# A change to a kernel

A Trainium2 kernel in raw Bass. Each change is traced through the code before it is run; then its result is given, and at the end why.

## The inputs

From the reference program:

~~~python
kernel_name = 'mk_seq_postln_d1_jaxref_r8_bbc902'
_drawn_inputs = setup_inputs
def setup_inputs(seed: int=0):
    np.random.seed(seed)
    _w = jnp.asarray
    def _L0_attn_setup():
        import jax, jax.numpy as jnp
        import numpy as np
        B, N, D = (4, 256, 128)
        H, HD = (16, 64)
        MAX_SEQ = 512
        INNER = H * HD
        def _rope_tables(n, head_dim):
            inv_freq = 1.0 / 10000.0 ** (jnp.arange(0, head_dim, 2, dtype=jnp.float32) / head_dim)
            pos = jnp.arange(n, dtype=jnp.float32)
            ang = pos[:, None] * inv_freq[None, :]
            return (jnp.sin(ang), jnp.cos(ang))
        key = jax.random.key(seed)
        ks = jax.random.split(key, 5)
        s = 0.02
        return {'x': jax.random.normal(ks[0], (B, N, D), dtype=jnp.float32), 'ln_gamma': jnp.ones((D,), jnp.float32), 'ln_beta': jnp.zeros((D,), jnp.float32), 'w_qkv': jax.random.normal(ks[1], (D, 3 * INNER), dtype=jnp.float32) * s, 'w_out': jax.random.normal(ks[2], (INNER, D), dtype=jnp.float32) * s, 'b_out': jnp.zeros((D,), jnp.float32)}
    _L0_attn_in = _L0_attn_setup()
    def _L0_ffn_setup():
        import jax, jax.numpy as jnp
        import numpy as np
        TOPK = 4
        key = jax.random.key(seed)
        ks = jax.random.split(key, 9)
        B, T, D = (4, 256, 128)
        E, H = (32, 128)
        HS = H * TOPK
        s = lambda k, shape, fan: jax.random.normal(k, shape, dtype=jnp.float32) / np.sqrt(fan)
        return {'x': jax.random.normal(ks[0], (B, T, D), dtype=jnp.float32), 'router_w': s(ks[1], (E, D), D), 'router_bias': jnp.zeros((E,), dtype=jnp.float32), 'gate_w': s(ks[2], (E, H, D), D), 'up_w': s(ks[3], (E, H, D), D), 'down_w': s(ks[4], (E, D, H), H), 'sgate_w': s(ks[5], (HS, D), D), 'sup_w': s(ks[6], (HS, D), D), 'sdown_w': s(ks[7], (D, HS), HS)}
    _L0_ffn_in = _L0_ffn_setup()
    _d = {'L0_attn_x': _L0_attn_in['x'], 'L0_attn_ln_gamma': _L0_attn_in['ln_gamma'], 'L0_attn_ln_beta': _L0_attn_in['ln_beta'], 'L0_attn_w_qkv': _L0_attn_in['w_qkv'], 'L0_attn_w_out': _L0_attn_in['w_out'], 'L0_attn_b_out': _L0_attn_in['b_out'], 'L0_ffn_router_w': _L0_ffn_in['router_w'], 'L0_ffn_router_bias': _L0_ffn_in['router_bias'], 'L0_ffn_gate_w': _L0_ffn_in['gate_w'], 'L0_ffn_up_w': _L0_ffn_in['up_w'], 'L0_ffn_down_w': _L0_ffn_in['down_w'], 'L0_ffn_sgate_w': _L0_ffn_in['sgate_w'], 'L0_ffn_sup_w': _L0_ffn_in['sup_w'], 'L0_ffn_sdown_w': _L0_ffn_in['sdown_w']}
    _x0 = _d['L0_attn_x']
    _d['L0_attn_x'] = jax.random.normal(jax.random.fold_in(jax.random.key(seed), 1), (4, 512, 128), dtype=_x0.dtype)
    del _x0
    return _d
def setup_inputs(seed=0):
    import zlib
    import numpy as np
    out = dict(_drawn_inputs(seed))
    spreads = {'L0_attn_ln_gamma': (1.0, 0.2),
     'L0_attn_ln_beta': (0.0, 0.1),
     'L0_attn_b_out': (0.0, 0.1),
     'L0_ffn_router_bias': (0.0, 0.1)}
    factors = {}
    for name, (base, spread) in spreads.items():
        noise = np.random.default_rng([zlib.crc32(name.encode()), seed]).standard_normal(out[name].shape)
        drawn = base * np.exp(spread * noise) if base else spread * noise
        out[name] = jnp.asarray(drawn.astype(out[name].dtype))
    for name, factor in factors.items():
        out[name] = (out[name] * factor).astype(out[name].dtype)
    return out
~~~

## The kernel

This version passes the check below. Parts that the changes do not touch are left out, as marked.

~~~python
from contextlib import ExitStack
import numpy as np
import concourse.bass as bass
from concourse import mybir
F32 = mybir.dt.float32
F32R = mybir.dt.float32r
ALU = mybir.AluOpType
ACT = mybir.ActivationFunctionType
AX_X = mybir.AxisListType.X
P = 128
BATCH, SEQ, D = 4, 512, 128
HEADS, HEAD_DIM = 16, 64
TILES = SEQ // P
PAIRS = HEADS // 2
HEAD_SLOTS = BATCH * HEADS
EXPERTS, HIDDEN, TOP_K = 32, 128, 4
SHARED = 4
BLOCKS = EXPERTS + SHARED
ITEMS = BLOCKS * BATCH
EPS = 1e-5
HALF = HEAD_DIM // 2
def positive(eng, sem, value):
    if not isinstance(value, int) or value > 0:
        eng.wait_ge(sem, value)
def run_slots(eng, slot, total, early, late):
    turns = total // 8
    for n in range(-early, 8):
        slot(n // 8, n % 8, lambda k, n=n: 0 <= n + k < total)
    with eng.Fori(1, turns - 1) as h:
        for r in range(8):
            slot(h, r, lambda k: True)
    for n in range(total - 8, total + late):
        slot(n // 8, n % 8, lambda k, n=n: 0 <= n + k < total)
def layer_program(nc, x, gamma, beta, wqkv, wout, bout, rope, router_w, router_b, ffn_w, out):
    with ExitStack() as ctx:
        def sb(name, shape, dt=F32):
            return ctx.enter_context(nc.sbuf_tensor(name, shape, dt))
        def sem(name):
            return ctx.enter_context(nc.semaphore(name))
        psum = ctx.enter_context(nc.psum_tensor("psum", [P, 8, 512], F32))
# ... lines 41 to 58 left out
        wqkv_raw = sb("wqkv_raw", [P, 3, P])
        wqkv_hi = sb("wqkv_hi", [P, 3, P], F32R)
        wqkv_lo = sb("wqkv_lo", [P, 3, P], F32R)
        wout_raw = sb("wout_raw", [P, 2, D])
        wout_hi = sb("wout_hi", [P, 2, D], F32R)
        wout_lo = sb("wout_lo", [P, 2, D], F32R)
        qk_flat = sb("qk_flat", [P, 2, SEQ])
        qk_swap = sb("qk_swap", [P, 2, SEQ])
        qk_hi = sb("qk_hi", [P, 2, SEQ], F32R)
        qk_lo = sb("qk_lo", [P, 2, SEQ], F32R)
        stacks = sb("stacks", [P, 2, 2, 3, SEQ], F32R)
        v_flat = sb("v_flat", [P, SEQ])
# ... lines 71 to 73 left out
        inv_sum = sb("inv_sum", [P, 4, TILES])
        probs = sb("probs", [P, 4, TILES, SEQ])
# ... lines 76 to 81 left out
        SENT = EXPERTS + 4
# ... lines 83 to 94 left out
        hidden_w = probs[:, 2, 0:2, :]
        hidden_hi = probsT_hi[:, 0:2, :]
# ... lines 97 to 112 left out
        resid_done = sem("resid_done")
        out_done = sem("out_done")
        wqkv_in = sem("wqkv_in")
        wout_in = sem("wout_in")
        wq_staged = [sem(f"wqkv_staged{m}") for m in range(3)]
        wo_staged = sem("wo_staged")
        wq_step = sem("wq_step")
        q_projected, k_projected, v_projected = sem("q_projected"), sem("k_projected"), sem("v_projected")
        q_flat_done, k_flat_done, v_flat_done = sem("q_flat_done"), sem("k_flat_done"), sem("v_flat_done")
        swapped = [sem("q_swapped"), sem("k_swapped")]
        rope_step = sem("rope_step")
        rotated = [sem("q_rotated"), sem("k_rotated")]
        stacked = [sem("q_stacked"), sem("k_stacked")]
        v_turned = sem("v_turned")
        v_hi_done, v_lo_done = sem("v_hi_done"), sem("v_lo_done")
        scored = sem("scored")
        maxed = sem("maxed")
        exped = sem("exped")
        inverted = sem("inverted")
        normalised = sem("normalised")
# ... lines 133 to 153 left out
        hidden_w_done = sem("hidden_w_done")
        hidden_hi_done, hidden_lo_done = sem("hidden_hi_done"), sem("hidden_lo_done")
        downed = sem("downed")
# ... lines 157 to 159 left out
        CONSTS = 16 * 7
        block = ctx.enter_context(nc.Block())
        def tiles_of(b):
            return slice(TILES * b, TILES * (b + 1))
        @block.sync
        def _(sp):
            for b in range(BATCH):
                sp.dma_start(x_tok[:, tiles_of(b), :], x_dram[:, b, :, :]).then_inc(x_in[b], 16)
                if b == 0:
                    sp.dma_start(wqkv_raw[:], wqkv[:, 0, :, :]).then_inc(wqkv_in, 16)
                    sp.dma_start(wout_raw[:], wout[:, 0, :, :]).then_inc(wout_in, 16)
            sp.dma_start(gamma_c[:], gamma).then_inc(consts_in, 16)
            sp.dma_start(beta_c[:], beta).then_inc(consts_in, 16)
            sp.dma_start(rope_sb[:], rope).then_inc(consts_in, 16)
            sp.dma_start(bout_row[:], bout).then_inc(consts_in, 16)
            sp.dma_start(rbias_row[:], router_b).then_inc(consts_in, 16)
            sp.dma_start(router_sb[:], router_w).then_inc(consts_in, 16)
            sp.dma_start(ffn_raw[:], ffn_w[:, 0:2, :, :]).then_inc(consts_in, 16)
            def value(v):
                if not isinstance(v, int):
                    sp.compute_val(v)
                return v
            def wait_all(*waits):
                for s, v in [(s, value(v)) for s, v in waits]:
                    positive(sp, s, v)
            def swap(m, done, w):
                wait_all((done, w + 1), (rotated[m], w))
                for piece in range(4):
                    src = HALF * piece
                    dst = HALF * (piece ^ 1)
                    sp.dma_start(qk_swap[dst:dst + HALF, m, :], qk_flat[src:src + HALF, m, :])\
                        .then_inc(swapped[m], 16)
            def stack(m, w, buf):
                wait_all((rotated[m], w + 1), (scored, 8 * w - 8))
                for s in range(2):
                    rows = slice(HEAD_DIM * s, HEAD_DIM * (s + 1))
                    top, low = slice(0, HEAD_DIM), slice(HEAD_DIM, P)
                    moves = [(stacks[top, buf, s, m, :], qk_hi), (stacks[low, buf, s, m, :], qk_lo)]
                    if m == 1:
                        moves += [(stacks[top, buf, s, 2, :], qk_lo), (stacks[low, buf, s, 2, :], qk_hi)]
                    for dst, src in moves:
                        sp.dma_start(dst.bitcast(F32), src[rows, m, :].bitcast(F32)).then_inc(stacked[m], 16)
            def slot(h, r, live):
                if r % 2 == 1 and live(3):
                    swap(0, q_flat_done, 4 * h + (r + 3) // 2)
                if r % 2 == 0 and live(2):
                    w, buf = 4 * h + (r + 2) // 2, (r + 2) // 2 % 2
                    swap(1, k_flat_done, w)
                    stack(0, w, buf)
                    stack(1, w, buf)
                if r == 0 and live(8):
                    nxt = value(h + 1)
                    for m in range(3):
                        sp.wait_ge(wq_staged[m], nxt)
                    sp.dma_start(wqkv_raw[:], wqkv[:, bass.ds(nxt, 1), :, :].rearrange("p a m n -> p (a m) n"))\
                        .then_inc(wqkv_in, 16)
                if r == 5 and live(0) and live(3):
                    nxt = value(h + 1)
                    sp.wait_ge(wo_staged, nxt)
                    sp.dma_start(wout_raw[:], wout[:, bass.ds(nxt, 1), :, :].rearrange("p a m n -> p (a m) n"))\
                        .then_inc(wout_in, 16)
            run_slots(sp, slot, HEAD_SLOTS, 3, 3)
            for par in range(2):
                sp.wait_ge(ffn_staged, par + 1)
                sp.dma_start(ffn_raw[:, par, :, :], ffn_w[:, 2 + par, :, :]).then_inc(ffn_in[par], 16)
            with sp.Fori(1, BLOCKS // 2 - 1) as h:
                for par in range(2):
                    block_no, count = value(2 * h + (2 + par)), value(2 * h + (par + 1))
                    sp.wait_ge(ffn_staged, count)
                    sp.dma_start(ffn_raw[:, par, :, :],
                                 ffn_w[:, bass.ds(block_no, 1), :, :].rearrange("p a m n -> p (a m) n"))\
                        .then_inc(ffn_in[par], 16)
            for b in range(BATCH):
                sp.wait_ge(normed, 2 * BATCH + b + 1)
                sp.dma_start(out_dram[:, b, :, :], sum_tok[:, tiles_of(b), :]).then_inc(out_done, 16)
            sp.wait_ge(out_done, 16 * BATCH)
        @block.tensor
        def _(pe):
            def three(dst, w_hi, w_lo, m_hi, m_lo, start=True, stop=True):
                nc.tensor.matmul(dst, w_lo, m_hi, start=start, stop=False)
                nc.tensor.matmul(dst, w_hi, m_lo, start=False, stop=False)
                return nc.tensor.matmul(dst, w_hi, m_hi, start=False, stop=stop)
            def turn_normed(norm):
                for b in range(BATCH):
                    pe.wait_ge(normed, BATCH * norm + b + 1)
                    for i in range(TILES):
                        mm = nc.tensor.transpose(psum[:, b, i * P:(i + 1) * P], sum_tok[:, TILES * b + i, :], ident[:])
                    mm.then_inc(norm_turned, 1)
            def turn_back(b):
                for i in range(TILES):
                    mm = nc.tensor.transpose(psum[:, 4 + b, i * P:(i + 1) * P], yT[:, b, i * P:(i + 1) * P], ident[:])
                mm.then_inc(back_turned, 1)
# ... lines 252 to 254 left out
            def slot(h, r, live):
                t = 8 * h + r
                for q in range(TILES):
                    c = 4 * t + q
                    if live(-2):
                        if q == 0:
                            pe.wait_ge(normalised, t - 1)
                        positive(pe, probsT_lo_done, c - 8 - 1)
                        for i in range(TILES):
                            mm = nc.tensor.transpose(psum[:, 2 + q % 2, i * P:(i + 1) * P],
                                                     probs[:, (r - 2) % 4, i, q * P:(q + 1) * P], ident[:])
                        mm.then_inc(probs_turned, 1)
                    if live(0):
                        if q == 0 and r % 2 == 0:
                            w = 4 * h + r // 2
                            pe.wait_ge(stacked[0], 64 * w + 64)
                            pe.wait_ge(stacked[1], 128 * w + 128)
                        positive(pe, exped, c - 1)
                        st = stacks[:, r // 2 % 2, r % 2]
# ... lines 274 to 278 left out
                    if live(-back):
                        j, rr = (q + 2) % 4, (r - back) % 8
                        pe.wait_ge(probsT_lo_done, c - 10 + 1)
                        if j == 0:
                            positive(pe, headT_lo_done, t - back - 1)
                            pair = 4 * h + (r - back) // 2
                            pe.wait_ge(v_lo_done, pair + 1)
                        lhs = v_parts[:, rr // 2, rr % 2, j, :]
                        dst = psum[:, 4 + rr % 2, :]
                        nc.tensor.matmul(dst, lhs, probsT_lo[:, j, :], start=(j == 0), stop=False)
                        nc.tensor.matmul(dst, lhs, probsT_hi[:, j, :], start=False, stop=(j == 3))\
                            .then_inc(mixed, 1)
                    if r % 2 == 1 and live(3):
                        b = (r + 3) // 2 % 4
                        w = 4 * h + (r + 3) // 2
                        if q == 1:
                            positive(pe, v_lo_done, w)
                            pe.wait_ge(wq_staged[0], h + 1 + (r + 3) // 8)
                            three(psum[:, 6, :], wqkv_hi[:, 0, :], wqkv_lo[:, 0, :], xT_hi[:, b, :],
                                  xT_lo[:, b, :]).then_inc(q_projected, 1)
                        if q == 3:
                            pe.wait_ge(q_flat_done, w + 1)
                            pe.wait_ge(wq_staged[1], h + 1 + (r + 3) // 8)
                            three(psum[:, 6, :], wqkv_hi[:, 1, :], wqkv_lo[:, 1, :], xT_hi[:, b, :],
                                  xT_lo[:, b, :]).then_inc(k_projected, 1)
                    if r % 2 == 0 and live(2):
                        b = (r + 2) // 2 % 4
                        w = 4 * h + (r + 2) // 2
                        if q == 1:
                            pe.wait_ge(k_flat_done, w + 1)
                            pe.wait_ge(wq_staged[2], h + 1 + (r + 2) // 8)
                            three(psum[:, 6, :], wqkv_hi[:, 2, :], wqkv_lo[:, 2, :], xT_hi[:, b, :],
                                  xT_lo[:, b, :]).then_inc(v_projected, 1)
                        if q == 3:
                            pe.wait_ge(v_flat_done, w + 1)
                            for i in range(TILES):
                                mm = nc.tensor.transpose(psum[:, 6, i * P:(i + 1) * P],
                                                         v_flat[:, i * P:(i + 1) * P], ident[:])
                            mm.then_inc(v_turned, 1)
                    if q == 3 and live(-3):
                        s = (r - 3) % 2
                        pe.wait_ge(headT_lo_done, t - 3 + 1)
                        pe.wait_ge(wo_staged, h + 1 + (r - 3) // 8)
                        if s == 0:
                            pe.wait_ge(y_added, BATCH + 4 * h + (r - 3) // 2)
                        three(psum[:, 7, :], wout_hi[:, s, :], wout_lo[:, s, :], headT_hi[:, s, :],
                              headT_lo[:, s, :], start=(s == 0), stop=(s == 1)).then_inc(head_projected, 1)
            run_slots(pe, slot, HEAD_SLOTS, 3, 3)
            pe.wait_ge(y_added, BATCH + HEAD_SLOTS // 2)
            for b in range(BATCH):
                turn_back(b)
            turn_normed(1)
            pe.wait_ge(summed, BATCH)
            pe.wait_ge(xT_done, 2 * BATCH)
# ... lines 333 to 340 left out
            for b in range(BATCH):
# ... lines 342 to 344 left out
                mm.then_inc(weights_turned, 1)
            def ffn_slot(h, r, live):
                k, par, b = 8 * h + r, r // 4, r % 4
                if live(0):
                    if b == 0:
                        pe.wait_ge(ffn_staged, 2 * h + par + 1)
                    positive(pe, silu_done, k)
                    three(psum[:, 4, :], ffn_hi[:, par, 0, :], ffn_lo[:, par, 0, :], xT_hi[:, b, :],
                          xT_lo[:, b, :]).then_inc(gated, 1)
                    positive(pe, hidden_done, k)
                    three(psum[:, 5, :], ffn_hi[:, par, 1, :], ffn_lo[:, par, 1, :], xT_hi[:, b, :],
                          xT_lo[:, b, :]).then_inc(upped, 1)
                    if isinstance(k, int) and k < BATCH:
                        pe.wait_ge(weightsT_done, BATCH)
                    positive(pe, hidden_w_done, k)
                    nc.tensor.matmul(psum[:, 6, :], pick_wide[:, par, :], weightsT[:, b, :],
                                     start=True, stop=True).then_inc(spread, 1)
                if live(-2):
                    r2 = (r - 2) % 8
                    par2, b2 = r2 // 4, r2 % 4
                    first = isinstance(k, int) and k - 2 < BATCH
                    last = isinstance(k, int) and k - 2 >= ITEMS - BATCH
                    pe.wait_ge(hidden_lo_done, k - 2 + 1)
                    three(psum[:, b2, :], ffn_hi[:, par2, 2, :], ffn_lo[:, par2, 2, :], hidden_hi[:, r2 % 2, :],
                          hidden_lo[:, r2 % 2, :], start=first, stop=last).then_inc(downed, 1)
            run_slots(pe, ffn_slot, ITEMS, 0, 2)
            pe.wait_ge(hidden_w_done, ITEMS)
            for b in range(BATCH):
                pe.wait_ge(ffn_y_out, b + 1)
                turn_back(b)
        @block.scalar
        def _(act):
            def norm_std(norm):
                for b in range(BATCH):
                    act.wait_ge(var_done, BATCH * norm + b + 1)
                    if norm == 0 and b == 0:
                        act.wait_ge(eps_set, 1)
                    nc.scalar.activation(std[:, tiles_of(b), :], mean_var[:, tiles_of(b), 1:2], ACT.Sqrt,
                                         bias=eps_c[:, 0:1]).then_inc(std_done, 1)
            def high_parts(norm):
                for b in range(BATCH):
                    act.wait_ge(xT_done, BATCH * norm + b + 1)
                    nc.scalar.activation(xT_hi[:, b, :], xT[:, b, :], ACT.Copy).then_inc(xT_hi_done, 1)
            norm_std(0)
            high_parts(0)
            def slot(h, r, live):
                t = 8 * h + r
                for q in range(TILES):
                    c = 4 * t + q
                    if live(-2):
                        act.wait_ge(probs_turned, c - 8 + 1)
                        positive(act, mixed, c - 8 - 3)
                        nc.scalar.activation(probsT_hi[:, q, :], psum[:, 2 + q % 2, :], ACT.Copy)\
                            .then_inc(probsT_hi_done, 1)
                    if live(0):
                        act.wait_ge(maxed, c + 1)
                        if q == 0:
                            positive(act, probs_turned, 4 * t - 12)
                        nc.scalar.activation(probs[:, r % 4, q, :], psum[:, q % 2, :], ACT.Exp,
                                             bias=neg_max[:, r % 4, q:q + 1],
                                             accum_out=row_sum[:, r % 4, q:q + 1]).then_inc(exped, 1)
                    if q == 1 and live(-3):
                        act.wait_ge(mixed, 4 * t - 8)
                        positive(act, head_projected, t - 3 - 1)
                        nc.scalar.activation(headT_hi[:, (r - 3) % 2, :], psum[:, 4 + (r - 3) % 2, :], ACT.Copy)\
                            .then_inc(headT_hi_done, 1)
                    if r % 2 == 1 and q == 2 and live(3):
                        w = 4 * h + (r + 3) // 2
                        act.wait_ge(q_projected, w + 1)
                        positive(act, rotated[0], w)
                        nc.scalar.activation(qk_flat[:, 0, :], psum[:, 6, :], ACT.Copy).then_inc(q_flat_done, 1)
                    if r % 2 == 0 and live(2):
                        w = 4 * h + (r + 2) // 2
                        if q == 0:
                            act.wait_ge(k_projected, w + 1)
                            positive(act, rotated[1], w)
                            nc.scalar.activation(qk_flat[:, 1, :], psum[:, 6, :], ACT.Copy)\
                                .then_inc(k_flat_done, 1)
                        if q == 2:
                            act.wait_ge(v_projected, w + 1)
                            positive(act, v_turned, w)
                            nc.scalar.activation(v_flat[:], psum[:, 6, :], ACT.Copy).then_inc(v_flat_done, 1)
                    if r % 2 == 1 and q == 0 and live(1):
                        w, buf = 4 * h + (r + 1) // 2, (r + 1) // 2 % 4
                        act.wait_ge(v_turned, w + 1)
                        positive(act, mixed, 8 * w - 24)
                        nc.scalar.activation(
                            v_parts[:, buf, :, :, 0:HEAD_DIM].rearrange("p s i d -> p i s d"),
                            psum[:, 6, :].rearrange("p (i s d) -> p i s d", i=TILES, s=2),
                            ACT.Copy).then_inc(v_hi_done, 1)
            run_slots(act, slot, HEAD_SLOTS, 3, 3)
            norm_std(1)
            for b in range(BATCH):
                act.wait_ge(norm_turned, BATCH + b + 1)
                nc.scalar.activation(xT[:, b, :], psum[:, b, :], ACT.Copy).then_inc(xT_done, 1)
            high_parts(1)
            act.wait_ge(r_step, 3)
            nc.scalar.activation(scores_r[:, :, 0:EXPERTS], logits[:], ACT.Exp).then_inc(r_exp, 1)
            for b in range(BATCH):
                act.wait_ge(weights_turned, b + 1)
                nc.scalar.activation(weightsT[:, b, :], psum[:, b, :], ACT.Copy).then_inc(weightsT_copied, 1)
            def ffn_slot(h, r, live):
                if live(0):
                    k = 8 * h + r
                    act.wait_ge(gated, k + 1)
                    positive(act, hidden_done, k - 1)
                    nc.scalar.activation(silu[:, r % 2, :], psum[:, 4, :], ACT.Silu).then_inc(silu_done, 1)
                    act.wait_ge(hidden_w_done, k + 1)
                    positive(act, downed, k - 1)
                    nc.scalar.activation(hidden_hi[:, r % 2, :], hidden_w[:, r % 2, :], ACT.Copy)\
                        .then_inc(hidden_hi_done, 1)
            run_slots(act, ffn_slot, ITEMS, 0, 0)
            for b in range(BATCH):
                act.wait_ge(downed, ITEMS - BATCH + b + 1)
                nc.scalar.activation(yT[:, b, :], psum[:, b, :], ACT.Copy).then_inc(ffn_y_out, 1)
            norm_std(2)
        @block.vector
        def _(dve):
            def norm_stats(norm, b):
                for n in range(TILES * b, TILES * (b + 1)):
                    ins = nc.vector.bn_stats(stats[:, n, :], (x_tok if norm == 0 else sum_tok)[:, n, :])
                ins.then_inc(stats_done, 1)
                dve.wait_ge(stats_done, BATCH * norm + b + 1)
                for n in range(TILES * b, TILES * (b + 1)):
                    ins = nc.vector.bn_aggr(mean_var[:, n, :], stats[:, n, :])
                ins.then_inc(var_done, 1)
            def norm_apply(norm, b):
                dve.wait_ge(std_done, BATCH * norm + b + 1)
                nc.vector.reciprocal(std[:, tiles_of(b), :], std[:, tiles_of(b), :]).then_inc(rstd_done, 1)
                dve.wait_ge(rstd_done, BATCH * norm + b + 1)
                for n in range(TILES * b, TILES * (b + 1)):
                    ins = nc.vector.tensor_scalar(sum_tok[:, n, :], (x_tok if norm == 0 else sum_tok)[:, n, :],
                                                  mean_var[:, n, 0:1], std[:, n, :], ALU.subtract, ALU.mult)
                ins.then_inc(normed, 1)
            def add_back(norm, b):
                dve.wait_ge(back_turned, BATCH * (norm - 1) + b + 1)
                nc.vector.tensor_tensor(sum_tok[:, tiles_of(b), :],
                                        psum[:, 4 + b, :].rearrange("p (i d) -> p i d", i=TILES),
                                        x_tok[:, tiles_of(b), :], ALU.add).then_inc(summed, 1)
                dve.wait_ge(summed, BATCH * (norm - 1) + b + 1)
            nc.vector.memset(eps_c[:], EPS).then_inc(eps_set, 1)
# ... lines 486 to 491 left out
            for b in range(BATCH):
                dve.wait_ge(norm_turned, b + 1)
                nc.vector.tensor_scalar(xT[:, b, :], psum[:, b, :], gamma_c[:, 0:1], beta_c[:, 0:1],
                                        ALU.mult, ALU.add).then_inc(xT_done, 1)
            for b in range(BATCH):
                dve.wait_ge(xT_hi_done, b + 1)
# ... lines 498 to 501 left out
            def slot(h, r, live):
                t = 8 * h + r
                for q in range(TILES):
                    c = 4 * t + q
                    if live(0):
                        dve.wait_ge(scored, c + 1)
                        if q == 0:
                            positive(dve, exped, 4 * t - 12)
                        nc.vector.tensor_reduce(neg_max[:, r % 4, q:q + 1], psum[:, q % 2, :], AX_X, ALU.max,
                                                negate=True).then_inc(maxed, 1)
                    if live(-2):
                        dve.wait_ge(probsT_hi_done, c - 8 + 1)
                        nc.vector.tensor_tensor(probsT_lo[:, q, :], psum[:, 2 + q % 2, :],
                                                probsT_hi[:, q, :].bitcast(F32), ALU.subtract)\
                            .then_inc(probsT_lo_done, 1)
                    if q == 0 and live(-1):
                        dve.wait_ge(exped, 4 * t)
                        positive(dve, normalised, t - 4)
                        nc.vector.reciprocal(inv_sum[:, (r - 1) % 4, :], row_sum[:, (r - 1) % 4, :])\
                            .then_inc(inverted, 1)
                    if q == 0 and r % 2 == 1 and live(1):
                        w, buf = 4 * h + (r + 1) // 2, (r + 1) // 2 % 4
                        dve.wait_ge(v_hi_done, w + 1)
                        for s in range(2):
                            ins = nc.vector.tensor_tensor(
                                v_parts[:, buf, s, :, HEAD_DIM:P],
                                psum[:, 6, :].rearrange("p (i s d) -> p i s d", i=TILES, s=2)[:, :, s, :],
                                v_parts[:, buf, s, :, 0:HEAD_DIM].bitcast(F32), ALU.subtract)
                        ins.then_inc(v_lo_done, 1)
                    if q == 2 and live(-3):
                        dve.wait_ge(headT_hi_done, t - 3 + 1)
                        nc.vector.tensor_tensor(headT_lo[:, (r - 3) % 2, :], psum[:, 4 + (r - 3) % 2, :],
                                                headT_hi[:, (r - 3) % 2, :].bitcast(F32), ALU.subtract)\
                            .then_inc(headT_lo_done, 1)
                    if q == 3 and r % 2 == 0 and live(-3):
                        w, b = 4 * h + (r - 3) // 2, (r - 3) // 2 % 4
                        dve.wait_ge(head_projected, 2 * w + 2)
                        dve.wait_ge(y_added, w + 1)
                        nc.vector.tensor_tensor(yT[:, b, :], psum[:, 7, :], yT[:, b, :], ALU.add)\
                            .then_inc(y_added, 1)
            run_slots(dve, slot, HEAD_SLOTS, 3, 3)
            dve.wait_ge(resid_done, 1)
            for b in range(BATCH):
                add_back(1, b)
                norm_stats(1, b)
            for b in range(BATCH):
                norm_apply(1, b)
# ... lines 549 to 553 left out
            def chain(ins):
                step[0] += 1
                ins.then_inc(r_step, 1)
                dve.wait_ge(r_step, step[0])
            def wide(v):
                return v.rearrange("p (n a) -> p n a", a=1).broadcast_to([P, 16, EXPERTS])
# ... lines 560 to 593 left out
            def ffn_slot(h, r, live):
                k = 8 * h + r
                if live(0):
                    dve.wait_ge(silu_done, k + 1)
                    dve.wait_ge(upped, k + 1)
                    nc.vector.tensor_tensor(hidden[:, r % 2, :], psum[:, 5, :], silu[:, r % 2, :], ALU.mult)\
                        .then_inc(hidden_done, 1)
                    dve.wait_ge(spread, k + 1)
                    dve.wait_ge(hidden_done, k + 1)
                    positive(dve, hidden_lo_done, k - 1)
                    nc.vector.tensor_tensor(hidden_w[:, r % 2, :], psum[:, 6, :], hidden[:, r % 2, :], ALU.mult)\
                        .then_inc(hidden_w_done, 1)
# ... lines 606 to 612 left out
        def _(pool):
            nc.gpsimd.memset(ident[:], 0.0).then_inc(ident_step, 1)
            pool.wait_ge(ident_step, 1)
            nc.gpsimd.affine_select(out=ident[:], in_=ident[:], compare_op=ALU.not_equal, fill=1.0, base=0,
                                    pattern=[[-1, P]], channel_multiplier=1).then_inc(ident_step, 1)
            picks = [0]
            def pick_chain(ins):
                picks[0] += 1
                ins.then_inc(pick_step, 1)
                pool.wait_ge(pick_step, picks[0])
            pick_chain(nc.gpsimd.memset(pick[:], 0.0))
            for first in (0, EXPERTS):
# ... lines 625 to 627 left out
            pick_chain(nc.gpsimd.affine_select(out=pick[:, EXPERTS:BLOCKS], in_=pick[:, EXPERTS:BLOCKS],
                                               compare_op=ALU.not_equal, fill=1.0, base=-2 * EXPERTS,
                                               pattern=[[0, SHARED]], channel_multiplier=1))
            nc.gpsimd.memset(scores_r[:, :, EXPERTS:SENT], -1.0).then_inc(r_sent, 1)
            pick_chain(nc.gpsimd.memset(ones_c[:], 1.0))
            rope_n, wq_n, ffn_n = [0], [0], [0]
            def split(hi, lo, raw, step, base, beside=None):
                one = ones_c[:, 0:1]
                if len(raw.shape) == 3:
                    one = one.rearrange("p (a b) -> p a b", a=1)
                nc.gpsimd.tensor_tensor(hi, raw, one.broadcast_to(list(raw.shape)), ALU.mult).then_inc(step, 1)
                if beside:
                    beside()
                pool.wait_ge(step, base + 1)
                return nc.gpsimd.tensor_tensor(lo, raw, hi.bitcast(F32), ALU.subtract)
            def stage_qkv(m, n):
                pool.wait_ge(wqkv_in, 16 * n + 16)
                used = (q_projected, k_projected, v_projected)[m]
                positive(pool, used, 4 * n)
                split(wqkv_hi[:, m, :], wqkv_lo[:, m, :], wqkv_raw[:, m, :], wq_step, 4 * n + m)\
                    .then_inc(wq_staged[m], 1)
            def stage_out(n):
                pool.wait_ge(wout_in, 16 * n + 16)
                positive(pool, head_projected, 8 * n)
                split(wout_hi[:], wout_lo[:], wout_raw[:], wq_step, 4 * n + 3).then_inc(wo_staged, 1)
            def rotate(m, w):
                done = (q_flat_done, k_flat_done)[m]
                pool.wait_ge(done, w + 1)
                pool.wait_ge(swapped[m], 64 * w + 64)
                base = 6 * w + 3 * m
                nc.gpsimd.tensor_tensor(qk_flat[:, m, :], qk_flat[:, m, :], rope_sb[:, m, 0, :], ALU.mult)
                nc.gpsimd.tensor_tensor(qk_swap[:, m, :], qk_swap[:, m, :], rope_sb[:, m, 1, :], ALU.mult)\
                    .then_inc(rope_step, 2)
                pool.wait_ge(rope_step, base + 2)
                positive(pool, stacked[m], (64 + 64 * m) * w)
                nc.gpsimd.tensor_tensor(qk_hi[:, m, :], qk_flat[:, m, :], qk_swap[:, m, :], ALU.add)
                nc.gpsimd.tensor_tensor(qk_flat[:, m, :], qk_flat[:, m, :], qk_swap[:, m, :], ALU.add)\
                    .then_inc(rope_step, 1)
                pool.wait_ge(rope_step, base + 3)
                nc.gpsimd.tensor_tensor(qk_lo[:, m, :], qk_flat[:, m, :], qk_hi[:, m, :].bitcast(F32),
                                        ALU.subtract).then_inc(rotated[m], 1)
            for m in range(3):
                stage_qkv(m, 0)
            stage_out(0)
            pool.wait_ge(consts_in, CONSTS)
            def slot(h, r, live):
                t = 8 * h + r
                if live(-1):
                    pool.wait_ge(inverted, t)
                    buf = (r - 1) % 4
                    nc.gpsimd.tensor_tensor(probs[:, buf, :, :], probs[:, buf, :, :],
                                            inv_sum[:, buf, :].rearrange("p (i a) -> p i a", a=1)
                                            .broadcast_to([P, TILES, SEQ]), ALU.mult).then_inc(normalised, 1)
                if r % 2 == 0 and live(2):
                    w = 4 * h + (r + 2) // 2
                    rotate(0, w)
                    rotate(1, w)
                if r == 4 and live(8 - 4):
                    stage_qkv(0, h + 1)
                    stage_qkv(1, h + 1)
                    stage_qkv(2, h + 1)
                if r == 3 and live(0) and (not isinstance(h, int) or h >= 1):
                    stage_out(h)
            run_slots(pool, slot, HEAD_SLOTS, 3, 3)
            pool.wait_ge(consts_in, CONSTS)
            nc.gpsimd.tensor_tensor(x_tok[:], x_tok[:], bout_row[:].rearrange("p (a d) -> p a d", a=1)
                                    .broadcast_to([P, BATCH * TILES, D]), ALU.add).then_inc(resid_done, 1)
            pool.wait_ge(probs_turned, 4 * HEAD_SLOTS)
            nc.gpsimd.memset(weights_tok[:, :, 2 * EXPERTS:P], 0.0).then_inc(pick_step, 1)
            pool.wait_ge(pick_step, picks[0] + 1)
            nc.gpsimd.memset(weights_tok[:, :, 2 * EXPERTS:2 * EXPERTS + 1], 1.0).then_inc(r_sent, 1)
            def stage_block(h, par):
                e = 2 * h + par
                if isinstance(h, int) and h == 0:
                    pool.wait_ge(consts_in, CONSTS)
                else:
                    pool.wait_ge(ffn_in[par], 16 * h)
                positive(pool, downed, 4 * e - 4)
                def widen():
                    nc.gpsimd.tensor_copy(pick_wide[:, par, :], pick[:, bass.ds(e, 1)].broadcast_to([P, P]))
                split(ffn_hi[:, par, :, :], ffn_lo[:, par, :, :], ffn_raw[:, par, :, :], ffn_step, e, widen)\
                    .then_inc(ffn_staged, 1)
            stage_block(0, 0)
            stage_block(0, 1)
            pool.wait_ge(normed, 2 * BATCH)
            pool.wait_ge(summed, BATCH)
            nc.gpsimd.tensor_copy(x_tok[:], sum_tok[:]).then_inc(resid_done, 1)
            def ffn_slot(h, r, live):
                k, par = 8 * h + r, r // 4
                if live(0):
                    pool.wait_ge(hidden_hi_done, k + 1)
                    nc.gpsimd.tensor_tensor(hidden_lo[:, r % 2, :], hidden_w[:, r % 2, :],
                                            hidden_hi[:, r % 2, :].bitcast(F32), ALU.subtract)\
                        .then_inc(hidden_lo_done, 1)
                if r % 4 == 2 and live(4) and (not isinstance(h, int) or h > 0 or par == 1):
                    if par == 0:
                        stage_block(h, 1)
                    else:
                        stage_block(h + 1, 0)
            run_slots(pool, ffn_slot, ITEMS, 0, 0)
def rope_tables():
    inv_freq = (np.float32(1.0) / np.float32(10000.0) ** (np.arange(0, HEAD_DIM, 2, dtype=np.float32) / np.float32(HEAD_DIM)))
    ang = np.arange(SEQ, dtype=np.float32)[None, :] * inv_freq.astype(np.float32)[:, None]
    cos, sin = np.cos(ang), np.sin(ang)
    cos = np.concatenate([cos] * 4, 0)
    sin = np.concatenate([-sin, sin] * 2, 0)
    k = np.stack([cos, sin], 1)
    return np.ascontiguousarray(np.stack([k * np.float32(HEAD_DIM ** -0.5), k], 1).astype(np.float32))
def kernel(**inputs):
# ... lines 737 to 763 left out
    args = [nc.dram_tensor(k, v.shape, _mybir.dt.from_np(v.dtype), kind="ExternalInput").ap()
            for k, v in arrays.items()]
    out = nc.dram_tensor("out_0", (BATCH, SEQ, D), _mybir.dt.float32, kind="ExternalOutput").ap()
# ... lines 767 to 770 left out
~~~

## The check

Each version is built for the chip and then run in the instruction-level simulator with its race detector on. The run must end, and the outputs must be finite and agree with the reference within bounds. A version can fail by a data race, a semaphore race, a deadlock, NaN or inf, wrong values, a read of memory that it has not written, or a refusal by the build. The simulator fills memory that was never written with NaN and refuses most reads of bytes that still belong to an earlier tile.

## Change 1, to the kernel above

~~~diff
--- before.py
+++ after.py
@@ -22,6 +22,8 @@
 def positive(eng, sem, value):
     if not isinstance(value, int) or value > 0:
         eng.wait_ge(sem, value)
+def at_most(value, limit):
+    return min(value, limit) if isinstance(value, int) else value
 def run_slots(eng, slot, total, early, late):
     turns = total // 8
     for n in range(-early, 8):
@@ -121,6 +123,8 @@
         q_flat_done, k_flat_done, v_flat_done = sem("q_flat_done"), sem("k_flat_done"), sem("v_flat_done")
         swapped = [sem("q_swapped"), sem("k_swapped")]
         rope_step = sem("rope_step")
+        turned_by = [sem("q_turned_by"), sem("k_turned_by")]
+        qk_hi_done = [sem("q_hi_done"), sem("k_hi_done")]
         rotated = [sem("q_rotated"), sem("k_rotated")]
         stacked = [sem("q_stacked"), sem("k_stacked")]
         v_turned = sem("v_turned")
@@ -200,11 +204,12 @@
                     for dst, src in moves:
                         sp.dma_start(dst.bitcast(F32), src[rows, m, :].bitcast(F32)).then_inc(stacked[m], 16)
             def slot(h, r, live):
-                if r % 2 == 1 and live(3):
-                    swap(0, q_flat_done, 4 * h + (r + 3) // 2)
+                if r % 2 == 1 and live(5):
+                    swap(0, q_flat_done, 4 * h + (r + 5) // 2)
+                if r % 2 == 0 and live(4):
+                    swap(1, k_flat_done, 4 * h + (r + 4) // 2)
                 if r % 2 == 0 and live(2):
                     w, buf = 4 * h + (r + 2) // 2, (r + 2) // 2 % 2
-                    swap(1, k_flat_done, w)
                     stack(0, w, buf)
                     stack(1, w, buf)
                 if r == 0 and live(8):
@@ -218,7 +223,7 @@
                     sp.wait_ge(wo_staged, nxt)
                     sp.dma_start(wout_raw[:], wout[:, bass.ds(nxt, 1), :, :].rearrange("p a m n -> p (a m) n"))\
                         .then_inc(wout_in, 16)
-            run_slots(sp, slot, HEAD_SLOTS, 3, 3)
+            run_slots(sp, slot, HEAD_SLOTS, 5, 3)
             for par in range(2):
                 sp.wait_ge(ffn_staged, par + 1)
                 sp.dma_start(ffn_raw[:, par, :, :], ffn_w[:, 2 + par, :, :]).then_inc(ffn_in[par], 16)
@@ -258,7 +263,7 @@
                     c = 4 * t + q
                     if live(-2):
                         if q == 0:
-                            pe.wait_ge(normalised, t - 1)
+                            pe.wait_ge(normalised, 4 * (t - 1))
                         positive(pe, probsT_lo_done, c - 8 - 1)
                         for i in range(TILES):
                             mm = nc.tensor.transpose(psum[:, 2 + q % 2, i * P:(i + 1) * P],
@@ -288,24 +293,24 @@
                         nc.tensor.matmul(dst, lhs, probsT_lo[:, j, :], start=(j == 0), stop=False)
                         nc.tensor.matmul(dst, lhs, probsT_hi[:, j, :], start=False, stop=(j == 3))\
                             .then_inc(mixed, 1)
-                    if r % 2 == 1 and live(3):
-                        b = (r + 3) // 2 % 4
-                        w = 4 * h + (r + 3) // 2
+                    if r % 2 == 1 and live(5):
+                        b = (r + 5) // 2 % 4
+                        w = 4 * h + (r + 5) // 2
                         if q == 1:
-                            positive(pe, v_lo_done, w)
-                            pe.wait_ge(wq_staged[0], h + 1 + (r + 3) // 8)
+                            positive(pe, v_lo_done, w - 1)
+                            pe.wait_ge(wq_staged[0], h + 1 + (r + 5) // 8)
                             three(psum[:, 6, :], wqkv_hi[:, 0, :], wqkv_lo[:, 0, :], xT_hi[:, b, :],
                                   xT_lo[:, b, :]).then_inc(q_projected, 1)
                         if q == 3:
                             pe.wait_ge(q_flat_done, w + 1)
-                            pe.wait_ge(wq_staged[1], h + 1 + (r + 3) // 8)
+                            pe.wait_ge(wq_staged[1], h + 1 + (r + 5) // 8)
                             three(psum[:, 6, :], wqkv_hi[:, 1, :], wqkv_lo[:, 1, :], xT_hi[:, b, :],
                                   xT_lo[:, b, :]).then_inc(k_projected, 1)
                     if r % 2 == 0 and live(2):
                         b = (r + 2) // 2 % 4
                         w = 4 * h + (r + 2) // 2
                         if q == 1:
-                            pe.wait_ge(k_flat_done, w + 1)
+                            pe.wait_ge(k_flat_done, at_most(w + 2, PAIRS * BATCH))
                             pe.wait_ge(wq_staged[2], h + 1 + (r + 2) // 8)
                             three(psum[:, 6, :], wqkv_hi[:, 2, :], wqkv_lo[:, 2, :], xT_hi[:, b, :],
                                   xT_lo[:, b, :]).then_inc(v_projected, 1)
@@ -323,7 +328,7 @@
                             pe.wait_ge(y_added, BATCH + 4 * h + (r - 3) // 2)
                         three(psum[:, 7, :], wout_hi[:, s, :], wout_lo[:, s, :], headT_hi[:, s, :],
                               headT_lo[:, s, :], start=(s == 0), stop=(s == 1)).then_inc(head_projected, 1)
-            run_slots(pe, slot, HEAD_SLOTS, 3, 3)
+            run_slots(pe, slot, HEAD_SLOTS, 5, 3)
             pe.wait_ge(y_added, BATCH + HEAD_SLOTS // 2)
             for b in range(BATCH):
                 turn_back(b)
@@ -408,22 +413,28 @@
                         positive(act, head_projected, t - 3 - 1)
                         nc.scalar.activation(headT_hi[:, (r - 3) % 2, :], psum[:, 4 + (r - 3) % 2, :], ACT.Copy)\
                             .then_inc(headT_hi_done, 1)
-                    if r % 2 == 1 and q == 2 and live(3):
-                        w = 4 * h + (r + 3) // 2
+                    if r % 2 == 1 and q == 2 and live(5):
+                        w = 4 * h + (r + 5) // 2
                         act.wait_ge(q_projected, w + 1)
                         positive(act, rotated[0], w)
                         nc.scalar.activation(qk_flat[:, 0, :], psum[:, 6, :], ACT.Copy).then_inc(q_flat_done, 1)
-                    if r % 2 == 0 and live(2):
+                    if r % 2 == 0 and q == 0 and live(4):
+                        w = 4 * h + (r + 4) // 2
+                        act.wait_ge(k_projected, w + 1)
+                        positive(act, rotated[1], w)
+                        nc.scalar.activation(qk_flat[:, 1, :], psum[:, 6, :], ACT.Copy).then_inc(k_flat_done, 1)
+                    if r % 2 == 0 and q == 2 and live(2):
                         w = 4 * h + (r + 2) // 2
-                        if q == 0:
-                            act.wait_ge(k_projected, w + 1)
-                            positive(act, rotated[1], w)
-                            nc.scalar.activation(qk_flat[:, 1, :], psum[:, 6, :], ACT.Copy)\
-                                .then_inc(k_flat_done, 1)
-                        if q == 2:
-                            act.wait_ge(v_projected, w + 1)
-                            positive(act, v_turned, w)
-                            nc.scalar.activation(v_flat[:], psum[:, 6, :], ACT.Copy).then_inc(v_flat_done, 1)
+                        act.wait_ge(v_projected, w + 1)
+                        positive(act, v_turned, w)
+                        nc.scalar.activation(v_flat[:], psum[:, 6, :], ACT.Copy).then_inc(v_flat_done, 1)
+                    for m, when in ((0, r % 2 == 0 and q == 3 and live(4)), (1, r % 2 == 1 and q == 1 and live(3))):
+                        if when:
+                            w = 4 * h + (r + 4 - m) // 2
+                            act.wait_ge(turned_by[m], w + 1)
+                            positive(act, stacked[m], (64 + 64 * m) * w)
+                            nc.scalar.activation(qk_hi[:, m, :], qk_flat[:, m, :], ACT.Copy)\
+                                .then_inc(qk_hi_done[m], 1)
                     if r % 2 == 1 and q == 0 and live(1):
                         w, buf = 4 * h + (r + 1) // 2, (r + 1) // 2 % 4
                         act.wait_ge(v_turned, w + 1)
@@ -432,7 +443,7 @@
                             v_parts[:, buf, :, :, 0:HEAD_DIM].rearrange("p s i d -> p i s d"),
                             psum[:, 6, :].rearrange("p (i s d) -> p i s d", i=TILES, s=2),
                             ACT.Copy).then_inc(v_hi_done, 1)
-            run_slots(act, slot, HEAD_SLOTS, 3, 3)
+            run_slots(act, slot, HEAD_SLOTS, 5, 3)
             norm_std(1)
             for b in range(BATCH):
                 act.wait_ge(norm_turned, BATCH + b + 1)
@@ -444,16 +455,17 @@
                 act.wait_ge(weights_turned, b + 1)
                 nc.scalar.activation(weightsT[:, b, :], psum[:, b, :], ACT.Copy).then_inc(weightsT_copied, 1)
             def ffn_slot(h, r, live):
+                k = 8 * h + r
                 if live(0):
-                    k = 8 * h + r
                     act.wait_ge(gated, k + 1)
                     positive(act, hidden_done, k - 1)
                     nc.scalar.activation(silu[:, r % 2, :], psum[:, 4, :], ACT.Silu).then_inc(silu_done, 1)
-                    act.wait_ge(hidden_w_done, k + 1)
-                    positive(act, downed, k - 1)
-                    nc.scalar.activation(hidden_hi[:, r % 2, :], hidden_w[:, r % 2, :], ACT.Copy)\
+                if live(-1):
+                    act.wait_ge(hidden_w_done, k)
+                    positive(act, downed, k - 2)
+                    nc.scalar.activation(hidden_hi[:, (r - 1) % 2, :], hidden_w[:, (r - 1) % 2, :], ACT.Copy)\
                         .then_inc(hidden_hi_done, 1)
-            run_slots(act, ffn_slot, ITEMS, 0, 0)
+            run_slots(act, ffn_slot, ITEMS, 0, 1)
             for b in range(BATCH):
                 act.wait_ge(downed, ITEMS - BATCH + b + 1)
                 nc.scalar.activation(yT[:, b, :], psum[:, b, :], ACT.Copy).then_inc(ffn_y_out, 1)
@@ -516,9 +528,15 @@
                             .then_inc(probsT_lo_done, 1)
                     if q == 0 and live(-1):
                         dve.wait_ge(exped, 4 * t)
-                        positive(dve, normalised, t - 4)
+                        positive(dve, normalised, 4 * (t - 4))
                         nc.vector.reciprocal(inv_sum[:, (r - 1) % 4, :], row_sum[:, (r - 1) % 4, :])\
                             .then_inc(inverted, 1)
+                    if q in (1, 3) and live(-1):
+                        dve.wait_ge(inverted, t)
+                        for i in (q - 1, q):
+                            nc.vector.tensor_scalar(probs[:, (r - 1) % 4, i, :], probs[:, (r - 1) % 4, i, :],
+                                                    inv_sum[:, (r - 1) % 4, i:i + 1], None, ALU.mult)\
+                                .then_inc(normalised, 1)
                     if q == 0 and r % 2 == 1 and live(1):
                         w, buf = 4 * h + (r + 1) // 2, (r + 1) // 2 % 4
                         dve.wait_ge(v_hi_done, w + 1)
@@ -539,7 +557,7 @@
                         dve.wait_ge(y_added, w + 1)
                         nc.vector.tensor_tensor(yT[:, b, :], psum[:, 7, :], yT[:, b, :], ALU.add)\
                             .then_inc(y_added, 1)
-            run_slots(dve, slot, HEAD_SLOTS, 3, 3)
+            run_slots(dve, slot, HEAD_SLOTS, 5, 3)
             dve.wait_ge(resid_done, 1)
             for b in range(BATCH):
                 add_back(1, b)
@@ -654,16 +672,14 @@
                 done = (q_flat_done, k_flat_done)[m]
                 pool.wait_ge(done, w + 1)
                 pool.wait_ge(swapped[m], 64 * w + 64)
-                base = 6 * w + 3 * m
                 nc.gpsimd.tensor_tensor(qk_flat[:, m, :], qk_flat[:, m, :], rope_sb[:, m, 0, :], ALU.mult)
                 nc.gpsimd.tensor_tensor(qk_swap[:, m, :], qk_swap[:, m, :], rope_sb[:, m, 1, :], ALU.mult)\
-                    .then_inc(rope_step, 2)
-                pool.wait_ge(rope_step, base + 2)
-                positive(pool, stacked[m], (64 + 64 * m) * w)
-                nc.gpsimd.tensor_tensor(qk_hi[:, m, :], qk_flat[:, m, :], qk_swap[:, m, :], ALU.add)
+                    .then_inc(rope_step, 1)
+                pool.wait_ge(rope_step, 2 * w + m + 1)
                 nc.gpsimd.tensor_tensor(qk_flat[:, m, :], qk_flat[:, m, :], qk_swap[:, m, :], ALU.add)\
-                    .then_inc(rope_step, 1)
-                pool.wait_ge(rope_step, base + 3)
+                    .then_inc(turned_by[m], 1)
+            def low_parts(m, w):
+                pool.wait_ge(qk_hi_done[m], w + 1)
                 nc.gpsimd.tensor_tensor(qk_lo[:, m, :], qk_flat[:, m, :], qk_hi[:, m, :].bitcast(F32),
                                         ALU.subtract).then_inc(rotated[m], 1)
             for m in range(3):
@@ -672,23 +688,20 @@
             pool.wait_ge(consts_in, CONSTS)
             def slot(h, r, live):
                 t = 8 * h + r
-                if live(-1):
-                    pool.wait_ge(inverted, t)
-                    buf = (r - 1) % 4
-                    nc.gpsimd.tensor_tensor(probs[:, buf, :, :], probs[:, buf, :, :],
-                                            inv_sum[:, buf, :].rearrange("p (i a) -> p i a", a=1)
-                                            .broadcast_to([P, TILES, SEQ]), ALU.mult).then_inc(normalised, 1)
-                if r % 2 == 0 and live(2):
-                    w = 4 * h + (r + 2) // 2
+                if r % 2 == 0 and live(4):
+                    w = 4 * h + (r + 4) // 2
                     rotate(0, w)
                     rotate(1, w)
-                if r == 4 and live(8 - 4):
+                    low_parts(0, w)
+                    low_parts(1, w)
+                if r == 2 and live(6):
                     stage_qkv(0, h + 1)
                     stage_qkv(1, h + 1)
+                if r == 5 and live(3):
                     stage_qkv(2, h + 1)
                 if r == 3 and live(0) and (not isinstance(h, int) or h >= 1):
                     stage_out(h)
-            run_slots(pool, slot, HEAD_SLOTS, 3, 3)
+            run_slots(pool, slot, HEAD_SLOTS, 5, 3)
             pool.wait_ge(consts_in, CONSTS)
             nc.gpsimd.tensor_tensor(x_tok[:], x_tok[:], bout_row[:].rearrange("p (a d) -> p a d", a=1)
                                     .broadcast_to([P, BATCH * TILES, D]), ALU.add).then_inc(resid_done, 1)
~~~

### Trace

1. The hunks in order.
   - `at_most` clamps an int.
   - New semaphores: `turned_by[2]`, `qk_hi_done[2]`.
   - SP: `swap(0)` moves to live(5), `swap(1)` to live(4), early becomes 5.
   - PE: `normalised` wait becomes `4 * (t - 1)`. The q and k projections into PSUM bank 6 move to live(5), with `v_lo_done` at `w - 1`. The v projection waits for `k_flat_done` at `at_most(w + 2, 32)`.
   - ACT: the `qk_flat` copies move, ACT now writes `qk_hi`, and FFN `hidden_hi` is delayed by one slot.
   - DVE: normalisation of `probs` moves here, four increments per head.
   - Pool: `rotate` is shortened, `low_parts` added, normalisation removed. `stage_qkv(0/1)` goes to `r == 2 and live(6)`, `stage_qkv(2)` to `r == 5 and live(3)`, early 5.

2. Normalisation. DVE at slot t handles head t-1 with i=0,1 at q=1 and i=2,3 at q=3, after `dve.wait_ge(inverted, t)` and, at q=0, `exped` 4t. Head t-2 is complete at count 4(t-1), which is what PE waits for: slot 2 wants 4, slot 9 wants 32, slot 65 wants 256. Reuse of `inv_sum` slot (t-1)%4 needs head t-5, count 4(t-4), as written. The scalar is an fp32 [P,1] in SBUF, legal on DVE. This part closes.

3. Rope chain. Is `qk_hi` overwritten while still being stacked? For m=0, w=5, ACT runs at slot 6, q=3, with `turned_by[0]` >= 6 and `stacked[0]` >= 320, which covers pairs 0 to 4. Pool then writes `qk_lo` only after `qk_hi_done[0]` >= 6, so it inherits the stacked wait. `rope_step` reaches 2w+1 after `rotate(0, w)` and 2w+2 after `rotate(1, w)`, matching `2 * w + m + 1`. ACT refills `qk_flat` only after `rotated[m]` >= w, which follows the last read in `low_parts`. No fault there.

4. Can this chain lock? At slot 11, PE q=1 waits for `wq_staged[0]` 3, which Pool gives in its slot 10 after `low_parts(1, 7)`. That needs ACT slot 11, q=1. ACT there needs `maxed` for q=1 and `mixed` 36, and PE issues those scores and mixes before the projection in the same q. SP `stack(1, 6)` in slot 10 needs `rotated[1]` 7, from Pool's slot 8, and scores only of slots below 10. The cycle does not close, so there is no deadlock here.

5. Bank 6 in the steady state. At slot 9, the q projection has w=7 and waits for `v_lo_done` 6, covering v pair 5, turned in slot 8. The k projection waits for `q_flat_done` 8. At slot 10 the v projection of pair 6 waits for `k_flat_done` 8, covering k pair 7. At slot 62, v pair 31 waits for min(33, 32)=32. The steady state and the end are protected. The k read is guarded by the v projection that follows it.

6. Does that guard exist at the start? Run PE from n=-5.
   - n=-5: h=-1, r=3, live(5) true, w=-4+4=0. At q=1 q pair 0 goes into bank 6. At q=3, after `q_flat_done` 1, k pair 0 goes into bank 6 and increments `k_projected` to 1.
   - n=-4: r=4. The v branch needs live(2), that is -2, false. Nothing is issued and nothing waits for `k_flat_done`.
   - n=-3: r=5, live(5) true, w=-4+5=1. At q=1, `positive(pe, v_lo_done, w - 1)` has value 0 and emits no wait. `wq_staged[0]` wants -1+1+10//8=1, already met. `three(psum[:, 6, :], ...)` then overwrites bank 6.

   ACT reads bank 6 for k pair 0 at n=-4, q=0: `act.wait_ge(k_projected, w + 1)` with w=0, then the copy to `qk_flat[:, 1, :]`, incrementing `k_flat_done`. PE waits for `k_flat_done` first in n=-2 (value 2), after the overwrite. Nothing in n=-3 orders the write after the read. The Trainium skill's PSUM page says a TensorE write and a ScalarE read in one bank × quadrant at the same time collide, with no arbitration. This is a data race on bank 6, and pair 0's k can also be damaged. The omitted score lines lie under live(0) and the helper lines precede `slot`, so neither acts in this slot by the printed guards.

7. Pool in its early slots. `if r == 5 and live(3)` at n=-3 has h=-1, r=5 and 0 <= 0 < 64, true. So `stage_qkv(2, 0)` runs a second time, after the initial `for m in range(3)`. `positive(pool, used, 0)` emits nothing. The copy rewrites `wqkv_hi[:, 2, :]` and `wqkv_lo[:, 2, :]`, while PE at n=-2 reads them for v pair 0 after `wq_staged[2]` >= 1, already met by the first staging. `k_flat_done` 2 traces back only to `rotated[1]` 1, in Pool slot -4. So the rewrite and the read are unordered: a second data race.

8. Consequences of the duplicate. `wq_step` runs one ahead, so later `pool.wait_ge(step, base + 1)` can pass before its own `hi` multiply is complete. `wq_staged[2]` reaches 2 early, so PE at slot 6 (wants 0+1+8//8=2) can use turn 0's v weights for turn 1, which would give wrong values. SP's raw reload at slot 0 can also pass without waiting for the duplicate's read. `stage_qkv(0/1)` at r=2 has no early slot (n=-6 is not run), and at n=61 live(3) is false.

9. FFN change. ACT at slot k does silu k and then `hidden_hi` for k-1 with `hidden_w_done` >= k and `downed` >= k-2, which frees slot (k-1)%2. DVE's `positive(dve, hidden_lo_done, k - 1)` protects `hidden_w`. PE's gate of k waits for silu k-1 and its down of k-2 for `hidden_lo_done` k-1, which ACT gives in slot k-1. Late 1 covers the last item. It holds.

10. Weighing. The earliest fault is in PE slot -3: bank 6 is rewritten with no order against ACT's read of k pair 0. It is structural and lies in straight-line code. The Pool duplicate adds further races soon after, and wrong values only later. No deadlock appears before them. The expected result is a failure reported as a data race.

Verdict before the run: it fails with a data race (chance of passing: 2 in 100).

### Result

The version failed with a data race.

~~~text
PsumBankConflict: PSUM bank conflict (core 0): Activation READ(psum) and the earlier PE WRITE(psum) both use PSUM bank 6, partitions 0-31, and nothing orders them: the earlier instruction is PE instruction #23 and engine Activation is only synchronized with PE instructions through #22.
Prior Instruction I-530 :  PE Matmult wait:S[wqkv_staged0]>=1 out=[dt.float32@psum_set+3072:[[4096, 128], [1, 512]]] in=[dt.float32r@xT_hi_set+512:[[2048, 128], [1, 512]], dt.float32r@wqkv_lo_set:[[384, 128], [1, 128]]] start_tensor_calc=True stop_tensor_calc=False tile_size=(128, 128) tile_position=(0, 0) 
Current Instruction I-2738 : ACT Activation wait:S[k_projected]>=1 out=[dt.float32@qk_flat_set+512:[[1024, 128], [1, 512]]] in=[dt.float32@psum_set+3072:[[4096, 128], [1, 512]], 0, 1, 0] func=ActivationFunctionType.Copy  update:S[k_flat_done]++1
~~~

## Trying a fix

Step 6: PE write #23, I-530, is pair 1's q projection in slot -3; I-2738 copies pair 0's k, ordered only through #22. PE needs `k_flat_done` at `w`. Step 7's duplicate needs `live(0)`; it also masks `stage_qkv` running before `stage_out(h)`, contrary to `wq_step`'s bases.

~~~diff
--- before.py
+++ after.py
@@ -120,4 +120,5 @@
         wo_staged = sem("wo_staged")
         wq_step = sem("wq_step")
+        wo_step = sem("wo_step")
         q_projected, k_projected, v_projected = sem("q_projected"), sem("k_projected"), sem("v_projected")
         q_flat_done, k_flat_done, v_flat_done = sem("q_flat_done"), sem("k_flat_done"), sem("v_flat_done")
@@ -299,4 +300,5 @@
                         if q == 1:
                             positive(pe, v_lo_done, w - 1)
+                            positive(pe, k_flat_done, w)
                             pe.wait_ge(wq_staged[0], h + 1 + (r + 5) // 8)
                             three(psum[:, 6, :], wqkv_hi[:, 0, :], wqkv_lo[:, 0, :], xT_hi[:, b, :],
@@ -663,10 +665,10 @@
                 used = (q_projected, k_projected, v_projected)[m]
                 positive(pool, used, 4 * n)
-                split(wqkv_hi[:, m, :], wqkv_lo[:, m, :], wqkv_raw[:, m, :], wq_step, 4 * n + m)\
+                split(wqkv_hi[:, m, :], wqkv_lo[:, m, :], wqkv_raw[:, m, :], wq_step, 3 * n + m)\
                     .then_inc(wq_staged[m], 1)
             def stage_out(n):
                 pool.wait_ge(wout_in, 16 * n + 16)
                 positive(pool, head_projected, 8 * n)
-                split(wout_hi[:], wout_lo[:], wout_raw[:], wq_step, 4 * n + 3).then_inc(wo_staged, 1)
+                split(wout_hi[:], wout_lo[:], wout_raw[:], wo_step, n).then_inc(wo_staged, 1)
             def rotate(m, w):
                 done = (q_flat_done, k_flat_done)[m]
@@ -698,5 +700,5 @@
                     stage_qkv(0, h + 1)
                     stage_qkv(1, h + 1)
-                if r == 5 and live(3):
+                if r == 5 and live(0) and live(3):
                     stage_qkv(2, h + 1)
                 if r == 3 and live(0) and (not isinstance(h, int) or h >= 1):
~~~

Slot -3 now waits for `k_flat_done` 1, given in ACT slot -4 without needing slot -3. The guard alone would lock Pool at slot 10: `wq_step` is 8 after the multiply, while `stage_qkv(0, 2)` wants 9, because `stage_out(1)` comes later. Separate counters give 3n+m+1 and n+1, matching each order. One semaphore is added. An ordering resting on left-out lines is the remaining risk; a pass is likely. Chance of passing: 88 in 100.

The patched version passed the check.

The run confirms that the bank 6 conflict is gone with all five edits together; no edit was run alone, and the patched version was not run on a chip. The wait cures the fault. The earlier staging slots, the moved normalisation and the FFN delay all stay. From slot -1 on, the new wait orders nothing further, since the v projection before it already waits for that copy.

## Why change 1 failed

The rule is the Trainium skill's on PSUM: software must order two engines' accesses to one bank and quadrant. In the earlier kernel v pair 0 stood between the k copy and q pair 1: it waited for `k_flat_done`, and q pair 1 waited for `v_lo_done` 1.

A run on a chip can go wrong too: such a collision raises `PSUM_COLLISION` and can return wrong data; a late read would get q instead of k (not run).

The trace in hindsight. The forecast before the first run was right. Step 6 decided it: the message names its bank and finds the two accesses unordered, and the operands and waits that it prints fit its slot.

Step 5 is false in "At slot 62, v pair 31": `live(2)` fails at 62, and v pair 31 is issued in slot 60. Step 8's "`wq_step` runs one ahead" holds at `stage_qkv(0, 1)` (6 against 5) but not throughout: the count is exact at `stage_qkv(0, 2)` (9 against 9) and three ahead at `stage_out(1)` (11 against 8). Without the duplicate, that wait for 9 would find only 8 and hang; step 4 closed the lock question without this count. Step 8 is also false in "SP's raw reload at slot 0 can also pass without waiting for the duplicate's read": earlier in slot 0 SP's `swap(1)` waits for `rotated[1]` 2, which Pool gives in its slot -2, after the duplicate in slot -3. Step 9 is false in "`hidden_lo_done` k-1, which ACT gives": Pool increments it.

Step 7's duplicate `stage_qkv(2, 0)` is real in the code but was not reported. The patched version removes it with `live(0) and live(3)` and counts the two kinds of staging apart. The failing run settles only the bank 6 doubt; the passing run shows that the edits work together, not that each was needed.

To carry over. When a software-pipelined producer is moved earlier than its neighbours in a shared buffer, such as a PSUM bank, run the warm-up slots by hand. Check that each overwrite is still ordered after the last reader, by its own wait or through others, where the intermediate stage is not live or a `positive` wait has value 0. Where moved calls share a step counter, recount its bases in the new order too.
